# Attention's constant term moved out of the product matmuls into a per-sequence sum of values, and the encoder projection row broadcast through a DRAM scratch tensor

A Trainium2 kernel in Tile, reviewed for correctness before it was run.

## The reference

~~~python
import numpy as np
import jax
import jax.numpy as jnp
def _softmax(x, axis=-1):
    return jax.nn.softmax(x, axis=axis)
def _gelu(x):
    return jax.nn.gelu(x, approximate=True)
def _silu(x):
    return jax.nn.silu(x)
def _sigmoid(x):
    return jax.nn.sigmoid(x)
def _layernorm(x, axis=-1, eps=1e-05):
    m = jnp.mean(x, axis=axis, keepdims=True)
    v = jnp.var(x, axis=axis, keepdims=True)
    return (x - m) / jnp.sqrt(v + eps)
def _scatter_add(tgt, idx, src, axis=0):
    return tgt.at[idx].add(src)
def _segment_sum(src, seg, n):
    return jax.ops.segment_sum(src, seg, n)
kernel_name = 'mk_decoder_preln_d1_seqx_r4_c02fbc'
def setup_inputs(seed: int=0):
    np.random.seed(seed)
    _w = jnp.asarray
    def _rec_inputs():
        import jax
        import jax.numpy as jnp
        _rk = jax.random.key(seed)
        x = -0.0003929 + 0.9999 * jax.random.normal(jax.random.fold_in(_rk, 1), (16, 256, 256), jnp.float32)
        _lenS = 256 - jax.random.randint(jax.random.fold_in(_rk, 7), (16,), 0, max(1, 256 // 4) + 1, jnp.int32)
        _lenS2 = 256 - jax.random.randint(jax.random.fold_in(_rk, 8), (16,), 0, max(1, 256 // 4) + 1, jnp.int32)
        _ctx_1024P = jax.random.normal(jax.random.fold_in(_rk, 11), (16, 16, 256), jnp.float32)
        _ctx_1024c = jax.random.dirichlet(jax.random.fold_in(_rk, 511), 0.3 * jnp.ones((16,), jnp.float32), (16, 256))
        _ctx_1024t = jnp.einsum('bsk,bkd->bsd', _ctx_1024c, _ctx_1024P)
        _ctx_1024t = _ctx_1024t * jax.lax.rsqrt(jnp.mean(jnp.square(_ctx_1024t)) + 1e-12) * 0.953939
        ctx_1024 = -1.52775e-05 + 0.999936 * (_ctx_1024t + 0.3 * jax.random.normal(jax.random.fold_in(_rk, 611), (16, 256, 256), jnp.float32))
        return (x, ctx_1024)
    x, ctx_1024 = _rec_inputs()
    def _L0_attn_setup():
        import jax, jax.numpy as jnp
        import numpy as np
        DIMS = 256
        HEAD = 16
        HD = DIMS // HEAD
        EPS = 1e-05
        def _freqs_base():
            hd2 = HD // 2
            top = 2595.0 * jnp.log10(jnp.asarray(1.0 + 4000.0 / 200.0, dtype=jnp.float32))
            mel = jnp.power(10.0, jnp.linspace(0.0, top, hd2, dtype=jnp.float32) / 2595.0) - 1.0
            return 200.0 * mel / 1000.0
        def _rope(x, theta):
            T = x.shape[2]
            freqs = theta / 220.0 * _freqs_base()
            ang = jnp.arange(T, dtype=jnp.float32)[:, None] * freqs
            cos, sin = (jnp.cos(ang), jnp.sin(ang))
            xr = x.reshape(*x.shape[:-1], HD // 2, 2)
            a, b = (xr[..., 0], xr[..., 1])
            rot = jnp.stack([a * cos - b * sin, a * sin + b * cos], axis=-1)
            return rot.reshape(x.shape).astype(x.dtype)
        def _taylor_softmax(x):
            t = 1.0 + x + 0.5 * x * x
            return t / jnp.sum(t, axis=-1, keepdims=True)
        key = jax.random.key(seed)
        ks = jax.random.split(key, 4)
        B, T = (1, 512)
        s = 1.0 / np.sqrt(DIMS)
        return {'x': jax.random.normal(ks[0], (B, T, DIMS), dtype=jnp.float32), 'ln_w': jnp.ones((DIMS,), dtype=jnp.float32), 'ln_b': jnp.zeros((DIMS,), dtype=jnp.float32), 'w_q': jax.random.normal(ks[1], (DIMS, DIMS), dtype=jnp.float32) * s, 'w_kv': jax.random.normal(ks[2], (DIMS, 2 * DIMS), dtype=jnp.float32) * s, 'w_o': jax.random.normal(ks[3], (DIMS, DIMS), dtype=jnp.float32) * s, 'theta': jnp.asarray(10000.0, dtype=jnp.float32)}
    _L0_attn_all = _L0_attn_setup()
    _L0_attn_in = {k: v for k, v in _L0_attn_all.items() if k in ('ln_w', 'ln_b', 'w_q', 'w_kv', 'w_o', 'theta')}
    del _L0_attn_all
    def _L0_xattn_setup():
        import jax, jax.numpy as jnp
        import numpy as np
        DIM = 256
        key = jax.random.key(seed)
        k1, k2, k3, k4 = jax.random.split(key, 4)
        decoder_states = jax.random.normal(k1, (32, 128, DIM), dtype=jnp.float32)
        encoder_states = jax.random.normal(k2, (32, 256, DIM), dtype=jnp.float32)
        bound = 1.0 / np.sqrt(2 * DIM)
        mlp_weight = jax.random.uniform(k3, (1, 2 * DIM), minval=-bound, maxval=bound, dtype=jnp.float32)
        mlp_bias = jax.random.uniform(k4, (1,), minval=-bound, maxval=bound, dtype=jnp.float32)
        return {'decoder_states': decoder_states, 'encoder_states': encoder_states, 'step': 0, 'mlp_weight': mlp_weight, 'mlp_bias': mlp_bias}
    _L0_xattn_all = _L0_xattn_setup()
    _L0_xattn_in = {k: v for k, v in _L0_xattn_all.items() if k in ('mlp_weight', 'mlp_bias')}
    del _L0_xattn_all
    def _L0_ffn_setup():
        import jax, jax.numpy as jnp
        import numpy as np
        H = 256
        M = 128
        E = 16
        TOP_K = 2
        SCALE = 2.5
        NORM_TOPK = True
        B, S = (1, 256)
        def _moe(x, gate_w, w_gate, w_up, w_down, ws_gate, ws_up, ws_down):
            T = x.shape[0]
            shared = jax.nn.silu(x @ ws_gate) * (x @ ws_up) @ ws_down
            scores = jax.nn.sigmoid(x.astype(jnp.float32) @ gate_w.T.astype(jnp.float32))
            topk_w, topk_idx = jax.lax.top_k(scores, TOP_K)
            if NORM_TOPK and TOP_K > 1:
                topk_w = topk_w / (topk_w.sum(-1, keepdims=True) + 1e-20)
            topk_w = topk_w * SCALE
            route = jnp.zeros((T, E), topk_w.dtype).at[jnp.arange(T)[:, None], topk_idx].set(topk_w)
            g = jnp.einsum('th,ehm->etm', x, w_gate)
            u = jnp.einsum('th,ehm->etm', x, w_up)
            eo = jnp.einsum('etm,emh->eth', jax.nn.silu(g) * u, w_down)
            routed = jnp.einsum('te,eth->th', route.astype(x.dtype), eo)
            return routed + shared
        key = jax.random.key(seed)
        ks = jax.random.split(key, 8)
        std = 0.02
        return {'hidden_states': jax.random.normal(ks[0], (B, S, H), jnp.float32), 'gate_w': jax.random.normal(ks[1], (E, H), jnp.float32) * std, 'w_gate': jax.random.normal(ks[2], (E, H, M), jnp.float32) * std, 'w_up': jax.random.normal(ks[3], (E, H, M), jnp.float32) * std, 'w_down': jax.random.normal(ks[4], (E, M, H), jnp.float32) * std, 'ws_gate': jax.random.normal(ks[5], (H, M), jnp.float32) * std, 'ws_up': jax.random.normal(ks[6], (H, M), jnp.float32) * std, 'ws_down': jax.random.normal(ks[7], (M, H), jnp.float32) * std}
    _L0_ffn_all = _L0_ffn_setup()
    _L0_ffn_in = {k: v for k, v in _L0_ffn_all.items() if k in ('gate_w', 'w_gate', 'w_up', 'w_down', 'ws_gate', 'ws_up', 'ws_down')}
    del _L0_ffn_all
    return {'x': x, 'ctx_1024': ctx_1024, 'L0_attn_ln_w': _L0_attn_in['ln_w'], 'L0_attn_ln_b': _L0_attn_in['ln_b'], 'L0_attn_w_q': _L0_attn_in['w_q'], 'L0_attn_w_kv': _L0_attn_in['w_kv'], 'L0_attn_w_o': _L0_attn_in['w_o'], 'L0_attn_theta': _L0_attn_in['theta'], 'L0_xattn_mlp_weight': _L0_xattn_in['mlp_weight'], 'L0_xattn_mlp_bias': _L0_xattn_in['mlp_bias'], 'L0_ffn_gate_w': _L0_ffn_in['gate_w'], 'L0_ffn_w_gate': _L0_ffn_in['w_gate'], 'L0_ffn_w_up': _L0_ffn_in['w_up'], 'L0_ffn_w_down': _L0_ffn_in['w_down'], 'L0_ffn_ws_gate': _L0_ffn_in['ws_gate'], 'L0_ffn_ws_up': _L0_ffn_in['ws_up'], 'L0_ffn_ws_down': _L0_ffn_in['ws_down']}
def reference(x, ctx_1024, L0_attn_ln_w, L0_attn_ln_b, L0_attn_w_q, L0_attn_w_kv, L0_attn_w_o, L0_attn_theta, L0_xattn_mlp_weight, L0_xattn_mlp_bias, L0_ffn_gate_w, L0_ffn_w_gate, L0_ffn_w_up, L0_ffn_w_down, L0_ffn_ws_gate, L0_ffn_ws_up, L0_ffn_ws_down):
    import jax
    import jax.numpy as jnp
    def _L0_attn_ref(x, ln_w, ln_b, w_q, w_kv, w_o, theta):
        import jax, jax.numpy as jnp
        import numpy as np
        DIMS = 256
        HEAD = 16
        HD = DIMS // HEAD
        EPS = 1e-05
        def _freqs_base():
            hd2 = HD // 2
            top = 2595.0 * jnp.log10(jnp.asarray(1.0 + 4000.0 / 200.0, dtype=jnp.float32))
            mel = jnp.power(10.0, jnp.linspace(0.0, top, hd2, dtype=jnp.float32) / 2595.0) - 1.0
            return 200.0 * mel / 1000.0
        def _rope(x, theta):
            T = x.shape[2]
            freqs = theta / 220.0 * _freqs_base()
            ang = jnp.arange(T, dtype=jnp.float32)[:, None] * freqs
            cos, sin = (jnp.cos(ang), jnp.sin(ang))
            xr = x.reshape(*x.shape[:-1], HD // 2, 2)
            a, b = (xr[..., 0], xr[..., 1])
            rot = jnp.stack([a * cos - b * sin, a * sin + b * cos], axis=-1)
            return rot.reshape(x.shape).astype(x.dtype)
        def _taylor_softmax(x):
            t = 1.0 + x + 0.5 * x * x
            return t / jnp.sum(t, axis=-1, keepdims=True)
        B, T, _ = x.shape
        mu = jnp.mean(x, axis=-1, keepdims=True)
        var = jnp.mean(jnp.square(x - mu), axis=-1, keepdims=True)
        h = (x - mu) * jax.lax.rsqrt(var + EPS) * ln_w + ln_b
        q = h @ w_q
        kv = h @ w_kv
        k, v = (kv[..., :DIMS], kv[..., DIMS:])
        def to_heads(t):
            return t.reshape(B, T, HEAD, HD).transpose(0, 2, 1, 3)
        q, k, v = (to_heads(q), to_heads(k), to_heads(v))
        scale = HD ** (-0.5)
        q = _rope(q, theta)
        k = _rope(k, theta)
        qk = jnp.einsum('bhkd,bhqd->bhkq', q, k) * scale
        attn = _taylor_softmax(qk)
        wv = jnp.einsum('bhkq,bhqd->bhkd', attn, v)
        wv = wv.transpose(0, 2, 1, 3).reshape(B, T, DIMS)
        return wv @ w_o
    def _L0_xattn_ref(decoder_states, encoder_states, step, mlp_weight, mlp_bias):
        import jax, jax.numpy as jnp
        import numpy as np
        DIM = 256
        w = mlp_weight[0]
        w_enc, w_dec = (w[:DIM], w[DIM:])
        enc_proj = encoder_states @ w_enc
        dec_proj = decoder_states @ w_dec
        attn = dec_proj[:, :, None] + enc_proj[:, None, :] + mlp_bias[0]
        return attn
    def _L0_ffn_ref(hidden_states, gate_w, w_gate, w_up, w_down, ws_gate, ws_up, ws_down):
        import jax, jax.numpy as jnp
        import numpy as np
        H = 256
        M = 128
        E = 16
        TOP_K = 2
        SCALE = 2.5
        NORM_TOPK = True
        B, S = (1, 256)
        def _moe(x, gate_w, w_gate, w_up, w_down, ws_gate, ws_up, ws_down):
            T = x.shape[0]
            shared = jax.nn.silu(x @ ws_gate) * (x @ ws_up) @ ws_down
            scores = jax.nn.sigmoid(x.astype(jnp.float32) @ gate_w.T.astype(jnp.float32))
            topk_w, topk_idx = jax.lax.top_k(scores, TOP_K)
            if NORM_TOPK and TOP_K > 1:
                topk_w = topk_w / (topk_w.sum(-1, keepdims=True) + 1e-20)
            topk_w = topk_w * SCALE
            route = jnp.zeros((T, E), topk_w.dtype).at[jnp.arange(T)[:, None], topk_idx].set(topk_w)
            g = jnp.einsum('th,ehm->etm', x, w_gate)
            u = jnp.einsum('th,ehm->etm', x, w_up)
            eo = jnp.einsum('etm,emh->eth', jax.nn.silu(g) * u, w_down)
            routed = jnp.einsum('te,eth->th', route.astype(x.dtype), eo)
            return routed + shared
        b, s, h = hidden_states.shape
        x = hidden_states.reshape(-1, h)
        out = _moe(x, gate_w, w_gate, w_up, w_down, ws_gate, ws_up, ws_down)
        return out.reshape(b, s, h)
    x = x + _L0_attn_ref(_layernorm(x, axis=-1), L0_attn_ln_w, L0_attn_ln_b, L0_attn_w_q, L0_attn_w_kv, L0_attn_w_o, L0_attn_theta)
    x = x + _L0_xattn_ref(_layernorm(x, axis=-1), ctx_1024, 0, L0_xattn_mlp_weight, L0_xattn_mlp_bias)
    x = x + _L0_ffn_ref(_layernorm(x, axis=-1), L0_ffn_gate_w, L0_ffn_w_gate, L0_ffn_w_up, L0_ffn_w_down, L0_ffn_ws_gate, L0_ffn_ws_up, L0_ffn_ws_down)
    return x
_drawn_inputs = setup_inputs
def setup_inputs(seed=0):
    import zlib
    import numpy as np
    out = dict(_drawn_inputs(seed))
    spreads = {'L0_attn_ln_w': (1.0, 0.6), 'L0_attn_ln_b': (0.0, 0.1)}
    factors = {'L0_ffn_gate_w': 3.358,
     'L0_ffn_w_gate': 3.144,
     'L0_ffn_w_up': 3.116,
     'L0_ffn_w_down': 3.112,
     'L0_ffn_ws_gate': 5.612,
     'L0_ffn_ws_up': 5.49,
     'L0_ffn_ws_down': 5.504}
    for name, (base, spread) in spreads.items():
        noise = np.random.default_rng([zlib.crc32(name.encode()), seed]).standard_normal(out[name].shape)
        drawn = base * np.exp(spread * noise) if base else spread * noise
        out[name] = jnp.asarray(drawn.astype(out[name].dtype))
    for name, factor in factors.items():
        out[name] = (out[name] * factor).astype(out[name].dtype)
    return out
~~~

## The kernel before

This version passed the check below.

~~~python
import math
from contextlib import ExitStack
import numpy as np
import concourse.bass as bass
import concourse.tile as tile
from concourse import mybir
from concourse._compat import with_exitstack
from concourse.bass import ds, ts
from concourse.masks import make_identity
F32 = mybir.dt.float32
AF = mybir.ActivationFunctionType
ALU = mybir.AluOpType
AX = mybir.AxisListType
PSUM = bass.MemoryType.PSUM
P = 128
EPS = 1e-5
HEADS, HD = 16, 16
TOP_SCALE = 2.5
FREQS_BASE = (
    0.0, 0.10897155106067657, 0.2773171067237854, 0.537386953830719,
    0.9391579627990723, 1.5598368644714355, 2.518697738647461, 4.000000953674316,
)
ROUND = 1.5 * 2.0**23
def two_pi_pieces():
    rest, pieces = 2 * math.pi, []
    for bits in (9, 21, 33):
        piece = math.floor(rest * 2.0**bits) / 2.0**bits
        pieces.append(piece)
        rest -= piece
    return pieces + [rest]
@with_exitstack
def decoder_kernel(
    ctx: ExitStack,
    tc: tile.TileContext,
    x: bass.AP,
    ctx_1024: bass.AP,
    ln_w: bass.AP,
    ln_b: bass.AP,
    w_q: bass.AP,
    w_kv: bass.AP,
    w_o: bass.AP,
    theta: bass.AP,
    mlp_weight: bass.AP,
    mlp_bias: bass.AP,
    gate_w: bass.AP,
    w_gate: bass.AP,
    w_up: bass.AP,
    w_down: bass.AP,
    ws_gate: bass.AP,
    ws_up: bass.AP,
    ws_down: bass.AP,
    out: bass.AP,
):
    nc = tc.nc
    B, T, D = x.shape
    E, _, M = w_gate.shape
    KT = D // P
    TT = T // P
    NT = B * TT
    H2 = 2 * HEADS
    GRP = HEADS // 4
    VW = 32
    HALF = HD // 2
    const = ctx.enter_context(tc.tile_pool(name="const", bufs=1))
    xin = ctx.enter_context(tc.tile_pool(name="xin", bufs=3))
    x_all = const.tile([P, NT, D], F32, name="x_all")
    loaded = {}
    def load(b):
        nc.sync.dma_start(out=x_all[:, ts(b, TT)], in_=x[b].rearrange("(t p) d -> p t d", p=P))
        ct = xin.tile([P, TT, D], F32, tag="c", name=f"c_{b}")
        nc.sync.dma_start(out=ct, in_=ctx_1024[b].rearrange("(t p) d -> p t d", p=P))
        loaded[b] = ct
    load(0)
    theta_bc = const.tile([P, 1], F32, name="theta_bc")
    nc.sync.dma_start(out=theta_bc, in_=theta.partition_broadcast(P))
    lnw_sb = const.tile([P, KT], F32, name="lnw_sb")
    lnb_sb = const.tile([P, KT], F32, name="lnb_sb")
    with nc.allow_non_contiguous_dma(reason="a feature to a partition, once"):
        nc.sync.dma_start(out=lnw_sb, in_=ln_w.rearrange("(k p) -> p k", p=P))
        nc.sync.dma_start(out=lnb_sb, in_=ln_b.rearrange("(k p) -> p k", p=P))
    wqkv = const.tile([P, KT, 3 * D], F32, name="wqkv")
    nc.sync.dma_start(out=wqkv[:, :, 0:D], in_=w_q.rearrange("(k p) f -> p k f", p=P))
    nc.sync.dma_start(out=wqkv[:, :, D : 3 * D], in_=w_kv.rearrange("(k p) f -> p k f", p=P))
    mlp_bc = const.tile([P, 2 * D], F32, name="mlp_bc")
    nc.sync.dma_start(out=mlp_bc, in_=mlp_weight[0].partition_broadcast(P))
    bias_bc = const.tile([P, 1], F32, name="bias_bc")
    nc.sync.dma_start(out=bias_bc, in_=mlp_bias.partition_broadcast(P))
    wo_sb = const.tile([P, KT, D], F32, name="wo_sb")
    for k in range(KT):
        half = w_o[ts(k, P)].rearrange("(j two d) f -> two j d f", two=2, d=HD)
        for i in range(2):
            nc.sync.dma_start(out=wo_sb[ts(i, P // 2), k], in_=half[i])
    gate_sb = const.tile([E, D], F32, name="gate_sb")
    nc.sync.dma_start(out=gate_sb, in_=gate_w)
    wg_sb = const.tile([P, E + 1, KT, M], F32, name="wg_sb")
    wu_sb = const.tile([P, E + 1, KT, M], F32, name="wu_sb")
    wd_sb = const.tile([M, E + 1, D], F32, name="wd_sb")
    def load_experts(part, parts):
        n = E // parts
        es = ds(part * n, n)
        for w_sb, w in ((wg_sb, w_gate), (wu_sb, w_up)):
            for e in range(part * n, part * n + n):
                nc.gpsimd.dma_start(out=w_sb[:, e], in_=w[e].rearrange("(k p) m -> p k m", p=P))
        nc.gpsimd.dma_start(out=wd_sb[:, es], in_=w_down[es].rearrange("e m d -> m e d"))
        if part == 0:
            nc.gpsimd.dma_start(out=wg_sb[:, E], in_=ws_gate.rearrange("(k p) m -> p k m", p=P))
            nc.gpsimd.dma_start(out=wu_sb[:, E], in_=ws_up.rearrange("(k p) m -> p k m", p=P))
            nc.gpsimd.dma_start(out=wd_sb[:, E], in_=ws_down)
    ident = const.tile([P, P], F32, name="ident")
    make_identity(nc, ident)
    ones = const.tile([P, T], F32, name="ones")
    nc.vector.memset(ones, 1.0)
    mask = const.tile([P, 2], F32, name="mask")
    for i in range(2):
        nc.vector.tensor_reduce(
            mask[:, i : i + 1], ident.rearrange("p (j two d) -> p two j d", two=2, d=HD)[:, i],
            AX.XY, ALU.add,
        )
    cosf = const.tile([P, TT, HALF, 2], F32, name="cosf")
    sinf = const.tile([P, TT, HALF, 2], F32, name="sinf")
    with tc.tile_pool(name="rope", bufs=1) as rp:
        def col(name):
            return rp.tile([P, 1], F32, name=name)
        q0, big, hi, lo, rem, th = (col(n) for n in ("q0", "big", "hi", "lo", "rem", "th"))
        inv = 1.0 / 220.0
        nc.vector.tensor_scalar(q0, theta_bc, inv, None, ALU.mult)
        nc.vector.tensor_scalar(big, q0, 4097.0, None, ALU.mult)
        nc.vector.tensor_tensor(lo, big, q0, ALU.subtract)
        nc.vector.tensor_tensor(hi, big, lo, ALU.subtract)
        nc.vector.tensor_tensor(lo, q0, hi, ALU.subtract)
        nc.vector.scalar_tensor_tensor(rem, hi, -220.0, theta_bc, ALU.mult, ALU.add)
        nc.vector.scalar_tensor_tensor(rem, lo, -220.0, rem, ALU.mult, ALU.add)
        nc.vector.scalar_tensor_tensor(th, rem, inv, q0, ALU.mult, ALU.add)
        freqs = rp.tile([P, HALF], F32, name="freqs")
        for j, f in enumerate(FREQS_BASE):
            nc.vector.memset(freqs[:, j : j + 1], f)
        nc.vector.tensor_scalar(freqs, freqs, th, None, ALU.mult)
        pos = rp.tile([P, TT], F32, name="pos")
        nc.gpsimd.iota(
            pos, pattern=[[P, TT]], base=0, channel_multiplier=1,
            allow_small_or_imprecise_dtypes=True,
        )
        def angles(name):
            return rp.tile([P, TT, HALF], F32, name=name)
        r, n, nh, c = (angles(k) for k in ("r", "n", "nh", "c"))
        for t in range(TT):
            nc.vector.tensor_scalar(r[:, t], freqs, pos[:, t : t + 1], None, ALU.mult)
        for near in (False, True):
            nc.vector.tensor_scalar(n, r, 1.0 / (2 * math.pi), ROUND, ALU.mult, ALU.add)
            nc.vector.tensor_scalar(n, n, ROUND, None, ALU.subtract)
            if not near:
                nc.vector.tensor_scalar(nh, n, 2.0**-11, ROUND, ALU.mult, ALU.add)
                nc.vector.tensor_scalar(nh, nh, ROUND, 2.0**11, ALU.subtract, ALU.mult)
                nc.vector.tensor_tensor(n, n, nh, ALU.subtract)
            for piece in two_pi_pieces():
                if not near:
                    nc.vector.scalar_tensor_tensor(r, nh, -piece, r, ALU.mult, ALU.add)
                nc.vector.scalar_tensor_tensor(r, n, -piece, r, ALU.mult, ALU.add)
        top = 3.1415925
        nc.vector.tensor_scalar(r, r, top, -top, ALU.min, ALU.max)
        nc.vector.scalar_tensor_tensor(c, r, -1.0, r, ALU.mult, ALU.max)
        nc.vector.tensor_scalar(c, c, -1.0, math.pi / 2, ALU.mult, ALU.add)
        nc.scalar.activation(r, r, AF.Sin)
        nc.scalar.activation(c, c, AF.Sin)
        for i in range(2):
            nc.vector.tensor_scalar(sinf[:, :, :, i], r, 2.0 * i - 1.0, None, ALU.mult)
            nc.vector.tensor_copy(cosf[:, :, :, i], c)
    h3T = const.tile([P, KT, NT * P], F32, name="h3T")
    gateT = const.tile([P, KT, E], F32, name="gateT")
    vaug_bufs = []
    for i in range(2):
        va = const.tile([P, TT, HEADS, VW], F32, name=f"vaug_{i}")
        nc.gpsimd.memset(va, 0.0)
        nc.gpsimd.memset(va[:, :, :, HD : HD + 1], 1.0)
        vaug_bufs.append(va)
    enc = const.tile([P, NT], F32, name="enc")
    neg_half = const.tile([P, TT], F32, name="neg_half")
    nc.vector.memset(neg_half, -0.5)
    with tc.tile_pool(name="work", bufs=2) as work, tc.tile_pool(
        name="small", bufs=4
    ) as small, tc.tile_pool(name="p_sc", bufs=2, space=PSUM) as p_sc, tc.tile_pool(
        name="p_av", bufs=2, space=PSUM
    ) as p_av, tc.tile_pool(name="p_t", bufs=2, space=PSUM) as p_t:
        def stats(src):
            mv = small.tile([P, TT, 2], F32, tag="mv", name="mv")
            for t in range(TT):
                st = small.tile([P, 6], F32, tag="st", name="st")
                nc.vector.bn_stats(st, src[:, t])
                nc.vector.bn_aggr(mv[:, t], st)
            return mv
        def rsqrt_eps(var):
            r = small.tile([P, TT], F32, tag="rs", name="rs")
            nc.gpsimd.tensor_scalar(r, var, 1.0, EPS, ALU.mult, ALU.add)
            nc.gpsimd.tensor_tensor(r, r, neg_half, ALU.pow)
            return r
        def normed(src, mv, r, tag):
            neg = small.tile([P, TT], F32, tag="neg", name="neg")
            nc.gpsimd.tensor_scalar(neg, mv[:, :, 0], -1.0, 1.0, ALU.mult, ALU.mult)
            h = work.tile([P, TT, D], F32, tag=tag, name=tag)
            for t in range(TT):
                nc.gpsimd.tensor_scalar(
                    h[:, t], src[:, t], neg[:, t : t + 1], r[:, t : t + 1], ALU.add, ALU.mult
                )
            return h
        class Sequence:
            def __init__(self, b):
                self.b = b
                self.x = x_all[:, ts(b, TT)]
            def norms(self, step):
                b = self.b
                if step == 0:
                    if b + 1 < B:
                        load(b + 1)
                    if b < 4:
                        load_experts(b, 4)
                    self.mv = stats(self.x)
                elif step == 1:
                    var = self.mv[:, :, 1]
                    r1 = rsqrt_eps(var)
                    v2 = small.tile([P, TT], F32, tag="v2", name="v2")
                    nc.gpsimd.tensor_tensor(v2, r1, r1, ALU.mult)
                    nc.gpsimd.tensor_tensor(v2, v2, var, ALU.mult)
                    r2 = rsqrt_eps(v2)
                    nc.gpsimd.tensor_tensor(r2, r2, r1, ALU.mult)
                    self.h = normed(self.x, self.mv, r2, "h")
                elif step == 2:
                    ct = loaded.pop(b)
                    for t in range(TT):
                        junk = work.tile([P, D], F32, tag="junk", name="junk_c")
                        nc.vector.scalar_tensor_tensor(
                            junk, ct[:, t], 1.0, mlp_bc[:, 0:D], ALU.mult, ALU.mult,
                            accum_out=enc[:, b * TT + t : b * TT + t + 1],
                        )
            def projections(self, step):
                if step == 0:
                    self.hT = work.tile([P, KT, T], F32, tag="hT", name="hT")
                    tp = p_t.tile([P, KT, T], F32, tag="t", name="tp_h")
                    for k in range(KT):
                        for t in range(TT):
                            nc.tensor.transpose(tp[:, k, ts(t, P)], self.h[:, t, ts(k, P)], ident)
                    for k in range(KT):
                        nc.scalar.activation(
                            self.hT[:, k], tp[:, k], AF.Identity,
                            bias=lnb_sb[:, k : k + 1], scale=lnw_sb[:, k : k + 1],
                        )
                    self.qkr = work.tile([P, TT, 2 * D], F32, tag="qkr", name="qkr", bufs=1)
                elif step in (1, 2):
                    self.project_qk(step - 1)
                elif step == 3:
                    self.va = va = vaug_bufs[self.b % 2]
                    pv = p_t.tile([P, TT, D], F32, tag="t", name="pv")
                    for t in range(TT):
                        for k in range(KT):
                            nc.tensor.matmul(
                                pv[:, t], lhsT=self.hT[:, k, ts(t, P)],
                                rhs=wqkv[:, k, 2 * D : 3 * D],
                                start=(k == 0), stop=(k == KT - 1),
                            )
                    for t in range(TT):
                        nc.scalar.copy(
                            va[:, t, :, 0:HD], pv[:, t].rearrange("p (h d) -> p h d", d=HD)
                        )
                elif step == 5:
                    self.qT = work.tile([P, KT, T], F32, tag="qT", name="qT")
                    nc.scalar.copy(self.qT, self.transposed(0))
                elif step == 6:
                    self.kT = kT = work.tile([P, 2, KT, T], F32, tag="kT", name="kT")
                    tp = self.transposed(D)
                    nc.scalar.activation(kT[:, 0], tp, AF.Copy, scale=mask[:, 0:1])
                    nc.vector.tensor_scalar(kT[:, 1], tp, mask[:, 1:2], None, ALU.mult)
            def project_qk(self, t):
                pq = p_t.tile([P, H2, HALF, 2], F32, tag="t", name="pq")
                pq_flat = pq.rearrange("p h i two -> p (h i two)")
                for k in range(KT):
                    nc.tensor.matmul(
                        pq_flat, lhsT=self.hT[:, k, ts(t, P)], rhs=wqkv[:, k, 0 : 2 * D],
                        start=(k == 0), stop=(k == KT - 1),
                    )
                rot = work.tile([P, H2, HD], F32, tag="rot", name="rot")
                m2 = work.tile([P, H2, HALF, 2], F32, tag="m2", name="m2")
                nc.vector.tensor_tensor(
                    rot, pq.rearrange("p h i two -> p h (i two)"),
                    cosf[:, t].rearrange("p i two -> p (i two)").unsqueeze(1)
                    .to_broadcast([P, H2, HD]),
                    ALU.mult,
                )
                nc.vector.tensor_tensor(
                    m2, pq[:, :, :, ::-1],
                    sinf[:, t].unsqueeze(1).to_broadcast([P, H2, HALF, 2]), ALU.mult,
                )
                nc.gpsimd.tensor_tensor(
                    self.qkr[:, t], rot.rearrange("p h d -> p (h d)"),
                    m2.rearrange("p h i two -> p (h i two)"), ALU.add,
                )
            def transposed(self, first):
                tp = p_t.tile([P, KT, T], F32, tag="t", name="tp_qk")
                for k in range(KT):
                    for t in range(TT):
                        nc.tensor.transpose(
                            tp[:, k, ts(t, P)], self.qkr[:, t, ds(first + k * P, P)], ident
                        )
                return tp
            def scores(self, g):
                scs = [p_sc.tile([P, 2, TT, T], F32, tag="sc", name=f"sc_{i}") for i in range(2)]
                for kt in range(TT):
                    for j in range(4):
                        rows = ts(j, 32)
                        nc.tensor.matmul(
                            scs[j // 2][:, j % 2, kt],
                            lhsT=self.kT[rows, g % 2, g // 2, ts(kt, P)],
                            rhs=self.qT[rows, g // 2],
                            start=True, stop=True,
                        )
                self.a = []
                for sc in scs:
                    a = work.tile([P, 2, TT, T], F32, tag="a", name="a", bufs=4)
                    nc.scalar.activation(a, sc, AF.Square, bias=1.0, scale=HD**-0.5)
                    self.a.append(a)
            def products(self, g, a):
                if g == 0:
                    self.xs = work.tile([P, GRP, T], F32, tag="xs", name="xs", bufs=1)
                if g % 2 == 0:
                    self.av = p_av.tile([P, 2, T], F32, tag="av", name="av")
                av = self.av
                for kt in range(TT):
                    for rhs in ("ones", "a"):
                        for j in range(4):
                            head = 8 * (g // 2) + 2 * j + g % 2
                            nc.tensor.matmul(
                                av[ts(j, 32), g % 2], lhsT=self.va[:, kt, head],
                                rhs=ones if rhs == "ones" else a[j // 2][:, j % 2, kt],
                                start=(kt == 0 and rhs == "ones"),
                                stop=(kt == TT - 1 and rhs == "a"),
                            )
                if g == 1:
                    nc.scalar.copy(self.xs[:, 0:2], av)
                elif g == 3:
                    nc.vector.tensor_copy(self.xs[:, 2:4], av)
            def rest(self, step):
                x1 = self.x
                if step in (2, 3):
                    self.normalise(step - 2)
                elif step == 5:
                    self.wvT = work.tile([P, KT, T], F32, tag="hT", name="wvT")
                    tp = p_t.tile([P, KT, T], F32, tag="t", name="tp_wv")
                    for k in range(KT):
                        for q in range(TT):
                            nc.tensor.transpose(
                                tp[:, k, ts(q, P)],
                                self.wv[:, q].rearrange("p h d -> p (h d)")[:, ts(k, P)], ident,
                            )
                    nc.scalar.copy(self.wvT, tp)
                elif step == 6:
                    py = p_t.tile([P, TT, D], F32, tag="t", name="py")
                    for q in range(TT):
                        for k in range(KT):
                            nc.tensor.matmul(
                                py[:, q], lhsT=self.wvT[:, k, ts(q, P)], rhs=wo_sb[:, k],
                                start=(k == 0), stop=(k == KT - 1),
                            )
                    nc.vector.tensor_tensor(x1, py, x1, ALU.add)
                    mv = stats(x1)
                    dec = small.tile([P, TT], F32, tag="dec", name="dec")
                    for t in range(TT):
                        junk = work.tile([P, D], F32, tag="junk", name="junk_d")
                        nc.vector.scalar_tensor_tensor(
                            junk, x1[:, t], mv[:, t, 0:1], mlp_bc[:, D : 2 * D],
                            ALU.subtract, ALU.mult, accum_out=dec[:, t : t + 1],
                        )
                    r = rsqrt_eps(mv[:, :, 1])
                    nc.gpsimd.tensor_tensor(dec, dec, r, ALU.mult)
                    nc.gpsimd.tensor_scalar(dec, dec, bias_bc, 0.0, ALU.add, ALU.add)
                    self.dec = dec
                elif step == 7:
                    pe = p_t.tile([P, T], F32, tag="t", name="pe")
                    for t in range(TT):
                        n = self.b * TT + t
                        nc.tensor.matmul(
                            pe[:, ts(t, P)], lhsT=enc[:, n : n + 1].to_broadcast([P, P]),
                            rhs=ident, start=True, stop=True,
                        )
                    for t in range(TT):
                        nc.vector.scalar_tensor_tensor(
                            x1[:, t], x1[:, t], self.dec[:, t : t + 1], pe, ALU.add, ALU.add
                        )
                    mv = stats(x1)
                    self.h3 = normed(x1, mv, rsqrt_eps(mv[:, :, 1]), "h3")
            def normalise(self, q):
                if q == 0:
                    self.wv = work.tile([P, TT, HEADS, HD], F32, tag="wv", name="wv", bufs=1)
                xt_ps = p_t.tile([P, HEADS, VW], F32, tag="t", name="xt_ps")
                for g in range(GRP):
                    nc.tensor.transpose(
                        xt_ps[:, ts(g, 4)].rearrange("p h d -> p (h d)"),
                        self.xs[:, g, ts(q, P)], ident,
                    )
                rec = small.tile([P, HEADS], F32, tag="rec", name="rec")
                nc.vector.reciprocal(rec, xt_ps[:, :, HD])
                nc.vector.tensor_tensor(
                    self.wv[:, q], xt_ps[:, :, 0:HD],
                    rec.unsqueeze(2).to_broadcast([P, HEADS, HD]), ALU.mult,
                )
            def transpose_h3(self, step):
                if step == 4:
                    tp = p_t.tile([P, KT, T], F32, tag="t", name="tp_h3")
                    for k in range(KT):
                        for t in range(TT):
                            nc.tensor.transpose(tp[:, k, ts(t, P)], self.h3[:, t, ts(k, P)], ident)
                    nc.scalar.copy(h3T[:, :, ts(self.b, T)], tp)
        tpg = p_t.tile([P, KT, E], F32, tag="t", name="tp_g")
        for k in range(KT):
            nc.tensor.transpose(tpg[:, k], gate_sb[:, ts(k, P)], ident[:E, :E])
        nc.vector.tensor_copy(gateT, tpg)
        seqs, pending = {}, None
        for i in range(B + 4):
            if i < B:
                seqs[i] = Sequence(i)
            a, p, c, r, h = (seqs.get(i - lag) for lag in range(5))
            for step in range(8):
                if step % 2 == 0:
                    if c:
                        c.scores(step // 2)
                else:
                    if pending:
                        s, g, squares = pending
                        s.products(g, squares)
                    pending = (c, step // 2, c.a) if c else None
                if r:
                    r.rest(step)
                if p:
                    p.projections(step)
                if h:
                    h.transpose_h3(step)
                if a:
                    a.norms(step)
            seqs.pop(i - 4, None)
    route = const.tile([P, NT, E], F32, name="route")
    with tc.tile_pool(name="router", bufs=1) as rt, tc.tile_pool(
        name="p_r", bufs=1, space=PSUM
    ) as p_r:
        pl = p_r.tile([P, NT, E], F32, name="pl")
        for t in range(NT):
            for k in range(KT):
                nc.tensor.matmul(
                    pl[:, t], lhsT=h3T[:, k, ts(t, P)], rhs=gateT[:, k],
                    start=(k == 0), stop=(k == KT - 1),
                )
        s = rt.tile([P, NT, E], F32, name="s")
        nc.scalar.activation(s, pl, AF.Sigmoid)
        rev = rt.tile([P, E], F32, name="rev")
        nc.gpsimd.iota(
            rev, pattern=[[-1, E]], base=E, channel_multiplier=0,
            allow_small_or_imprecise_dtypes=True,
        )
        def wide(ap):
            return ap.unsqueeze(2).to_broadcast([P, NT, E])
        tops, hots = [], []
        for i in range(2):
            top = rt.tile([P, NT], F32, name=f"top_{i}")
            first = rt.tile([P, NT], F32, name=f"first_{i}")
            hot = rt.tile([P, NT, E], F32, name=f"hot_{i}")
            nc.vector.tensor_reduce(top, s, AX.X, ALU.max)
            nc.vector.tensor_tensor(hot, s, wide(top), ALU.is_equal)
            nc.vector.tensor_tensor(
                hot, hot, rev.unsqueeze(1).to_broadcast([P, NT, E]), ALU.mult
            )
            nc.vector.tensor_reduce(first, hot, AX.X, ALU.max)
            nc.vector.tensor_tensor(hot, hot, wide(first), ALU.is_equal)
            if i == 0:
                nc.vector.scalar_tensor_tensor(s, hot, -4.0, s, ALU.mult, ALU.add)
            tops.append(top)
            hots.append(hot)
        norm = rt.tile([P, NT], F32, name="norm")
        nc.vector.tensor_tensor(norm, tops[0], tops[1], ALU.add)
        nc.vector.tensor_scalar(norm, norm, 1e-20, None, ALU.add)
        nc.vector.reciprocal(norm, norm)
        for top, hot in zip(tops, hots):
            nc.vector.tensor_tensor(top, top, norm, ALU.mult)
            nc.vector.tensor_scalar(top, top, TOP_SCALE, None, ALU.mult)
            nc.vector.tensor_tensor(hot, hot, wide(top), ALU.mult)
        nc.vector.tensor_tensor(route, hots[0], hots[1], ALU.add)
    TB = 4
    out_t = out.rearrange("b (t p) d -> p (b t) d", p=P)
    with tc.tile_pool(name="ew", bufs=3) as ew, tc.tile_pool(
        name="p_gu", bufs=2, space=PSUM
    ) as p_gu, tc.tile_pool(name="p_eo", bufs=4, space=PSUM) as p_eo:
        def hidden(blk, e):
            cols = ts(blk, TB * P)
            pg = p_gu.tile([M, TB * P], F32, tag="g", name="pg")
            pu = p_gu.tile([M, TB * P], F32, tag="u", name="pu")
            for ps, w in ((pg, wg_sb), (pu, wu_sb)):
                for k in range(KT):
                    nc.tensor.matmul(
                        ps, lhsT=w[:, e, k], rhs=h3T[:, k, cols],
                        start=(k == 0), stop=(k == KT - 1),
                    )
            hid = ew.tile([M, TB * P], F32, tag="hid", name="hid")
            nc.scalar.activation(hid, pg, AF.Silu)
            nc.vector.tensor_tensor(hid, hid, pu, ALU.mult)
            return hid
        def add_out(blk, e, hid):
            for half in range(TB // 2):
                eo = p_eo.tile([P, 2, D], F32, tag="eo", name="eo")
                for i in range(2):
                    nc.tensor.matmul(
                        eo[:, i], lhsT=hid[:, ts(2 * half + i, P)], rhs=wd_sb[:, e],
                        start=True, stop=True,
                    )
                t0 = blk * TB + 2 * half
                if e == E:
                    nc.vector.tensor_tensor(x_all[:, ds(t0, 2)], x_all[:, ds(t0, 2)], eo, ALU.add)
                    continue
                for i in range(2):
                    acc = x_all[:, t0 + i]
                    nc.vector.scalar_tensor_tensor(
                        acc, eo[:, i], route[:, t0 + i, e : e + 1], acc, ALU.mult, ALU.add
                    )
        work_list = [(blk, e) for blk in range(NT // TB) for e in (E, *range(E))]
        hid_next = hidden(*work_list[0])
        for i, (blk, e) in enumerate(work_list):
            hid = hid_next
            if i + 1 < len(work_list):
                hid_next = hidden(*work_list[i + 1])
            add_out(blk, e, hid)
            if e == E - 1:
                nc.sync.dma_start(out=out_t[:, ts(blk, TB)], in_=x_all[:, ts(blk, TB)])
_INS = [
    "x", "ctx_1024", "L0_attn_ln_w", "L0_attn_ln_b", "L0_attn_w_q", "L0_attn_w_kv", "L0_attn_w_o",
    "L0_attn_theta", "L0_xattn_mlp_weight", "L0_xattn_mlp_bias", "L0_ffn_gate_w", "L0_ffn_w_gate",
    "L0_ffn_w_up", "L0_ffn_w_down", "L0_ffn_ws_gate", "L0_ffn_ws_up", "L0_ffn_ws_down",
]
def kernel(**inputs):
    import concourse.bacc as bacc
    from concourse.bass_utils import run_bass_kernel_spmd
    nc = bacc.Bacc("TRN2", target_bir_lowering=False, num_devices=1)
    arrays, args = {}, []
    for name in _INS:
        a = np.ascontiguousarray(inputs[name])
        if a.ndim == 0:
            a = a.reshape(1)
        arrays[f"in_{name}_dram"] = a
        args.append(
            nc.dram_tensor(
                f"in_{name}_dram", a.shape, mybir.dt.from_np(a.dtype), kind="ExternalInput"
            ).ap()
        )
    shape = inputs["x"].shape
    args.append(nc.dram_tensor("out_dram", shape, F32, kind="ExternalOutput").ap())
    with tile.TileContext(nc) as tc:
        decoder_kernel(tc, *args)
    r = run_bass_kernel_spmd(nc, [arrays], core_ids=[0])
    return r.results[0]["out_dram"]
~~~

## The change

The Taylor softmax weight is proportional to (1 + s)² + 1, and the "+1" part was accumulated by a second set of matmuls against a tile of ones. The change computes that part once per sequence: the scalar engine sums the normalised features over tokens with `accum_out`, one small matmul turns the sums into a value sum on every partition, and `normalise` adds it together with the constant `T` in the denominator. The encoder projection row is no longer broadcast by matmuls against the identity. It is written to a DRAM scratch row and read back with a partition broadcast, which frees tensor-engine time and a PSUM tile per sequence.

~~~diff
--- before.py
+++ after.py
@@ -61,9 +61,9 @@
     GRP = HEADS // 4
     VW = 32
     HALF = HD // 2
     const = ctx.enter_context(tc.tile_pool(name="const", bufs=1))
-    xin = ctx.enter_context(tc.tile_pool(name="xin", bufs=3))
+    xin = ctx.enter_context(tc.tile_pool(name="xin", bufs=2))
     x_all = const.tile([P, NT, D], F32, name="x_all")
     loaded = {}
     def load(b):
         nc.sync.dma_start(out=x_all[:, ts(b, TT)], in_=x[b].rearrange("(t p) d -> p t d", p=P))
@@ -107,10 +107,8 @@
             nc.gpsimd.dma_start(out=wu_sb[:, E], in_=ws_up.rearrange("(k p) m -> p k m", p=P))
             nc.gpsimd.dma_start(out=wd_sb[:, E], in_=ws_down)
     ident = const.tile([P, P], F32, name="ident")
     make_identity(nc, ident)
-    ones = const.tile([P, T], F32, name="ones")
-    nc.vector.memset(ones, 1.0)
     mask = const.tile([P, 2], F32, name="mask")
     for i in range(2):
         nc.vector.tensor_reduce(
             mask[:, i : i + 1], ident.rearrange("p (j two d) -> p two j d", two=2, d=HD)[:, i],
@@ -172,8 +170,9 @@
         va = const.tile([P, TT, HEADS, VW], F32, name=f"vaug_{i}")
         nc.gpsimd.memset(va, 0.0)
         nc.gpsimd.memset(va[:, :, :, HD : HD + 1], 1.0)
         vaug_bufs.append(va)
+    enc_rows = nc.dram_tensor("enc_rows", [B, T], F32, kind="Internal").ap()
     enc = const.tile([P, NT], F32, name="enc")
     neg_half = const.tile([P, TT], F32, name="neg_half")
     nc.vector.memset(neg_half, -0.5)
     with tc.tile_pool(name="work", bufs=2) as work, tc.tile_pool(
@@ -230,19 +229,26 @@
                         nc.vector.scalar_tensor_tensor(
                             junk, ct[:, t], 1.0, mlp_bc[:, 0:D], ALU.mult, ALU.mult,
                             accum_out=enc[:, b * TT + t : b * TT + t + 1],
                         )
+                elif step == 4:
+                    with nc.allow_non_contiguous_dma(reason="a word to a token"):
+                        nc.sync.dma_start(
+                            out=enc_rows[b].rearrange("(t p) -> p t", p=P), in_=enc[:, ts(b, TT)]
+                        )
             def projections(self, step):
                 if step == 0:
                     self.hT = work.tile([P, KT, T], F32, tag="hT", name="hT")
                     tp = p_t.tile([P, KT, T], F32, tag="t", name="tp_h")
                     for k in range(KT):
                         for t in range(TT):
                             nc.tensor.transpose(tp[:, k, ts(t, P)], self.h[:, t, ts(k, P)], ident)
+                    self.hsum = small.tile([P, KT], F32, tag="hsum", name="hsum")
                     for k in range(KT):
                         nc.scalar.activation(
                             self.hT[:, k], tp[:, k], AF.Identity,
                             bias=lnb_sb[:, k : k + 1], scale=lnw_sb[:, k : k + 1],
+                            accum_out=self.hsum[:, k : k + 1],
                         )
                     self.qkr = work.tile([P, TT, 2 * D], F32, tag="qkr", name="qkr", bufs=1)
                 elif step in (1, 2):
                     self.project_qk(step - 1)
@@ -259,8 +265,19 @@
                     for t in range(TT):
                         nc.scalar.copy(
                             va[:, t, :, 0:HD], pv[:, t].rearrange("p (h d) -> p h d", d=HD)
                         )
+                elif step == 4:
+                    ps = p_t.tile([P, HEADS, HD], F32, tag="t", name="ps_vsum")
+                    for k in range(KT):
+                        nc.tensor.matmul(
+                            ps.rearrange("p h d -> p (h d)"),
+                            lhsT=self.hsum[:, k : k + 1].to_broadcast([P, P]),
+                            rhs=wqkv[:, k, 2 * D : 3 * D],
+                            start=(k == 0), stop=(k == KT - 1),
+                        )
+                    self.vsum = work.tile([P, HEADS, HD], F32, tag="vsum", name="vsum", bufs=2)
+                    nc.scalar.copy(self.vsum, ps)
                 elif step == 5:
                     self.qT = work.tile([P, KT, T], F32, tag="qT", name="qT")
                     nc.scalar.copy(self.qT, self.transposed(0))
                 elif step == 6:
@@ -322,23 +339,26 @@
                 if g % 2 == 0:
                     self.av = p_av.tile([P, 2, T], F32, tag="av", name="av")
                 av = self.av
                 for kt in range(TT):
-                    for rhs in ("ones", "a"):
-                        for j in range(4):
-                            head = 8 * (g // 2) + 2 * j + g % 2
-                            nc.tensor.matmul(
-                                av[ts(j, 32), g % 2], lhsT=self.va[:, kt, head],
-                                rhs=ones if rhs == "ones" else a[j // 2][:, j % 2, kt],
-                                start=(kt == 0 and rhs == "ones"),
-                                stop=(kt == TT - 1 and rhs == "a"),
-                            )
+                    for j in range(4):
+                        head = 8 * (g // 2) + 2 * j + g % 2
+                        nc.tensor.matmul(
+                            av[ts(j, 32), g % 2], lhsT=self.va[:, kt, head],
+                            rhs=a[j // 2][:, j % 2, kt],
+                            start=(kt == 0), stop=(kt == TT - 1),
+                        )
                 if g == 1:
                     nc.scalar.copy(self.xs[:, 0:2], av)
                 elif g == 3:
                     nc.vector.tensor_copy(self.xs[:, 2:4], av)
             def rest(self, step):
                 x1 = self.x
+                if step == 0:
+                    self.enc_row = work.tile([P, T], F32, tag="enc_row", name="enc_row")
+                    nc.sync.dma_start(
+                        out=self.enc_row, in_=enc_rows[self.b].partition_broadcast(P)
+                    )
                 if step in (2, 3):
                     self.normalise(step - 2)
                 elif step == 5:
                     self.wvT = work.tile([P, KT, T], F32, tag="hT", name="wvT")
@@ -371,15 +391,9 @@
                     nc.gpsimd.tensor_tensor(dec, dec, r, ALU.mult)
                     nc.gpsimd.tensor_scalar(dec, dec, bias_bc, 0.0, ALU.add, ALU.add)
                     self.dec = dec
                 elif step == 7:
-                    pe = p_t.tile([P, T], F32, tag="t", name="pe")
-                    for t in range(TT):
-                        n = self.b * TT + t
-                        nc.tensor.matmul(
-                            pe[:, ts(t, P)], lhsT=enc[:, n : n + 1].to_broadcast([P, P]),
-                            rhs=ident, start=True, stop=True,
-                        )
+                    pe = self.enc_row
                     for t in range(TT):
                         nc.vector.scalar_tensor_tensor(
                             x1[:, t], x1[:, t], self.dec[:, t : t + 1], pe, ALU.add, ALU.add
                         )
@@ -394,11 +408,15 @@
                         xt_ps[:, ts(g, 4)].rearrange("p h d -> p (h d)"),
                         self.xs[:, g, ts(q, P)], ident,
                     )
                 rec = small.tile([P, HEADS], F32, tag="rec", name="rec")
-                nc.vector.reciprocal(rec, xt_ps[:, :, HD])
+                nc.vector.tensor_scalar(rec, xt_ps[:, :, HD], float(T), None, ALU.add)
+                nc.vector.reciprocal(rec, rec)
                 nc.vector.tensor_tensor(
-                    self.wv[:, q], xt_ps[:, :, 0:HD],
+                    self.wv[:, q], xt_ps[:, :, 0:HD], self.vsum, ALU.add
+                )
+                nc.vector.tensor_tensor(
+                    self.wv[:, q], self.wv[:, q],
                     rec.unsqueeze(2).to_broadcast([P, HEADS, HD]), ALU.mult,
                 )
             def transpose_h3(self, step):
                 if step == 4:
~~~

## The check

The check is the build for the chip, then a run in the instruction-level simulator with its race detector on. The run must end, and the outputs must be finite and agree with the reference within bounds. The ways it can end:

A. it passes
B. a data race: two accesses to the same memory (SBUF, PSUM or DRAM) that nothing orders, a PSUM bank conflict among them
C. a semaphore race: a wait that different increments can meet, or an increment or clear that is not ordered with a wait and can change what the wait sees
D. deadlock or hang: instructions wait on each other for ever, whether the build finds the cycle, the simulator stops, or the run times out
E. NaN or inf turns up in an output or on the way
F. wrong values: finite, but they differ from the reference by more than the check allows
G. a read of memory that was never written or still holds another tile's data, or an access out of bounds
H. the build refuses the kernel: no space, an operand or instruction that the hardware rules do not allow, or a check of the builder such as low-precision accumulation
I. the chip stops the program with an error

## The review, before the run

**Head order in `normalise` (least trusted).**
- `products` uses `head = 8 * (g // 2) + 2 * j + g % 2` and writes it to `av[ts(j, 32), g % 2]`. The transposes then fill `xt_ps[:, ts(g, 4)]`.
- Slot 4g+j of `xt_ps` therefore holds head 8(g//2)+2j+g%2. Slots 0..7 hold heads 0, 2, 4, 6, 1, 3, 5, 7, and slots 8..15 repeat this plus 8.
- `wo_sb` is loaded through `"(j two d) f -> two j d f"`, so its rows follow the same permutation. That is why the old code was right: the ones matmuls ran per head inside the same slot.
- The new `vsum` comes from `rhs=wqkv[:, k, 2 * D : 3 * D]`, whose columns are in natural head order. It is copied unpermuted by `nc.scalar.copy(self.vsum, ps)`.
- `nc.vector.tensor_tensor(self.wv[:, q], xt_ps[:, :, 0:HD], self.vsum, ALU.add)` then adds natural slot s to permuted slot s. Only slots 0, 7, 8 and 15 agree. Slot 1 holds head 2 but gets head 1's sum. Twelve of sixteen heads get another head's value sum.
- Nothing reorders either side, and all shapes agree, so nothing refuses it.

**Size of that error.**
- With `ln_w` spread 0.6 and `ln_b` spread 0.1, a token sum of a feature is about 34, and a `vsum` entry is of the same size.
- The mean of `a` is about 5, so the denominator is near 256·6.2 ≈ 1590. Each term is about 0.02, and a swapped one is wrong by about 0.03.
- The attention output is about 0.15, so this is a large fraction of it. It passes through `w_o`, two layernorms and the FFN, and can flip top-2 choices. An fp32 comparison should see it.

**DRAM scratch (second doubt).**
- `enc_rows` is a plain `nc.dram_tensor`, not a pool tile. It is written in `norms` step 4 at trip b and read in `rest` step 0 at trip b+3, both from `nc.sync`.
- "DMA: Bandwidth & Descriptors" says that a shared queue does not order a read after a write; only the completion semaphore does. If dependency tracking ignores raw DRAM tensors, this is a race.
- It would be clearest at the tail: only the reads for sequences 13 and 14 lie between `write(15)` and `read(15)`. If DRAM accesses are tracked by tensor, it is ordered. No line of the code settles this.

**Checked and found safe.**
- Algebra: Σ(a+1)v = Σav + Σv, and the denominator is Σa + 256. `float(T)` is right, and column `HD` of `va` is 1.
- `hsum`: `accum_out` sums the scaled and biased `hT` over T, per feature. It is written at step 0 and read at step 4 of the same trip, with four slots.
- `vsum`, two slots: written at trip b+1 step 4, last read at trip b+3 step 3. `vsum(b+2)` is written at trip b+3 step 4, after that read in code order.
- `xin` at two slots: `ct(b+1)` loads while `ct(b)` is in use. `ct(b+2)` comes after step 2 of trip b.
- `enc_row`: loaded at step 0, read at step 7, two slots. Its index t·128+p matches `enc[:, b*TT+t]`.
- PSUM: `p_sc` 4 banks, `p_av` 2, `p_t` 2, total 8. `ps_vsum` is 1 KiB with a single accumulation group. Groups for different `j` sit in different quadrants, and the g and g+1 groups in one bank run one after the other. This respects the zero-region rule in "PSUM — Partial Sum Buffer".
- SBUF: about 140.5 KB const, 4 KB `xin`, 65.5 KB `work` and 1.2 KB `small` give about 211.3 KB. The limit is about 213.0 KB (208 KiB), so it is tight but fits.
- No slot cycle: every `t` tile is drained by work that comes earlier or next in code order.
- No new NaN source: the denominator is at least 256.

Chances: A 0.05, B 0.24, C 0.01, D 0.02, E 0.01, F 0.61, G 0.02, H 0.03, I 0.01.

Forecast: F

## The result

The version gave wrong values.

~~~text
output 0 (16, 256, 256): relative error 6.338e-02 (under 2e-2 is asked for); farthest at (3, 202, 36): -6.559372901916504 for -3.09145450592041
~~~

## The repair

A later version passed the same check. Against the failing version:

~~~diff
--- before.py
+++ after.py
@@ -276,7 +276,11 @@
                             start=(k == 0), stop=(k == KT - 1),
                         )
                     self.vsum = work.tile([P, HEADS, HD], F32, tag="vsum", name="vsum", bufs=2)
-                    nc.scalar.copy(self.vsum, ps)
+                    for i in range(2):
+                        nc.scalar.copy(
+                            self.vsum[:, ts(i, 8)].rearrange("p (two j) d -> p two j d", two=2),
+                            ps[:, ts(i, 8)].rearrange("p (j two) d -> p two j d", two=2),
+                        )
                 elif step == 5:
                     self.qT = work.tile([P, KT, T], F32, tag="qT", name="qT")
                     nc.scalar.copy(self.qT, self.transposed(0))
~~~

## Why

**The fault.** Two operands of one addition list the heads in different orders.

`products` places head `8 * (g // 2) + 2 * j + g % 2` at `av[ts(j, 32), g % 2]`. The copies to `xs` keep g as the second index, and `normalise` transposes each g into `xt_ps[:, ts(g, 4)]`. Slot 4g+j of `xt_ps` therefore holds that head. For slots 0 to 7 the heads are 0, 2, 4, 6, 1, 3, 5, 7, and slots 8 to 15 are the same plus 8.

The output projection already expects this order. `wo_sb` is filled from `"(j two d) f -> two j d f"`, so row 64i+16j+d of block k belongs to head 8k+2j+i, the head in slot 8k+4i+j.

The new sum is made from `rhs=wqkv[:, k, 2 * D : 3 * D]`, whose columns run over heads 0 to 15 in order. `nc.scalar.copy(self.vsum, ps)` keeps that order. The line `self.wv[:, q], xt_ps[:, :, 0:HD], self.vsum, ALU.add` then adds slot to slot. Only slots 0, 7, 8 and 15 agree; the other twelve receive another head's value sum.

The old code could not make this mistake. Its matmuls against `ones` used the same `lhsT=self.va[:, kt, head]` and the same output slot as the matmuls against `a`. The denominator is unaffected, because its added constant `float(T)` is the same for every head.

**From there to the message.** By estimate from the input spreads, a `vsum` entry is about 34 and the denominator about 1590. A swapped term is then wrong by about 0.03, against attention output of about 0.15. All values stay finite and all shapes match, so nothing stops before the comparison.

The error goes through `w_o` into the residual, then through two layernorms, the cross term, the router and the FFN. The check reports 6.338e-02 against 2e-2. At (3, 202, 36) the two printed values differ by about 3.47.

**The repair.** It replaces the single copy by two, one for each group of eight heads. The destination view `"p (two j) d -> p two j d"` addresses slot 8i+4·two+j. The source view `"p (j two) d -> p two j d"` addresses head 8i+2j+two. That is exactly the slot-to-head map of `products` and `wo_sb`, so the addition pairs each head with its own sum.

This cures the arithmetic and does not merely quiet the check. The diff has no other lines, and with it the check passes.

**What this says of the other changes.** The `enc_rows` round trip, `xin` at two slots, `accum_out` into `hsum`, the removal of the ones matmuls and the `float(T)` term are untouched by the repair and stand in the passing version. They did not cause the failure.

**Not settled.** No run separates the direct residual error from what the FFN adds. Whether changed top-2 choices account for the farthest element is not shown.

## On a chip

The fault would do the same harm on a chip: the instructions are legal and add the wrong heads' sums, giving finite wrong outputs with no error. This rests on the indices in the code; no chip run is shown.

## The review in hindsight

The review was right, and the deciding step was to write out the head held by each slot and compare it with the source of the new operand: "Slot 1 holds head 2 but gets head 1's sum." It used the `wo_sb` load as independent evidence that the permuted order was intended. It also explained why the old code, whose matmuls against `ones` ran per head inside the same slot, was right.

The size estimate then turned a wrong index into a forecast of F. It covered the attention output and left the growth through the FFN unquantified, which was enough here.

The second doubt, the race on `enc_rows` (B at 0.24), was not borne out. The repaired version keeps those DMAs unchanged and passes with the race detector on. The review said that no line of the code settled it, and that was fair from the text alone.

## What to carry to other kernels

When a term computed inside a loop is hoisted out and added back later, write down the index order of both operands at the point where they meet. Equal shapes prove nothing if one side was laid out by a formula such as `8 * (g // 2) + 2 * j + g % 2`. Look for other places that already compensate for the layout, such as a weight loaded through a rearrange: they are evidence of the order that the new operand must follow where it joins that data.
